# A change to a kernel

A Trainium2 kernel in Tile. Each change is traced through the code before it is run; then its result is given, and at the end why.

## The inputs

From the reference program:

~~~python
kernel_name = 'mk_cond_seq_d1_seqx_r2_8b4419'
_drawn_inputs = setup_inputs
def setup_inputs(seed: int=0):
    np.random.seed(seed)
    _w = jnp.asarray
    def _rec_inputs():
        import jax
        import jax.numpy as jnp
        _rk = jax.random.key(seed)
        x = -0.0003929 + 0.9999 * jax.random.normal(jax.random.fold_in(_rk, 1), (4, 1024, 512), jnp.float32)
        _lenS = 1024 - jax.random.randint(jax.random.fold_in(_rk, 7), (4,), 0, max(1, 1024 // 4) + 1, jnp.int32)
        _lenS2 = 1024 - jax.random.randint(jax.random.fold_in(_rk, 8), (4,), 0, max(1, 1024 // 4) + 1, jnp.int32)
        cond_256 = -0.0209273 + 1.04763 * jax.random.normal(jax.random.fold_in(_rk, 11), (4, 128), jnp.float32)
        return (x, cond_256)
    x, cond_256 = _rec_inputs()
    def _L0_cond_setup():
        import jax, jax.numpy as jnp
        import numpy as np
        EPS = 1e-06
        def act_quant(x):
            scale = 127.0 / jnp.clip(jnp.max(jnp.abs(x), axis=-1, keepdims=True), 1e-05, None)
            return jnp.clip(jnp.round(x * scale), -128.0, 127.0) / scale
        def weight_quant(w):
            scale = 1.0 / jnp.clip(jnp.mean(jnp.abs(w)), 1e-05, None)
            return jnp.clip(jnp.round(w * scale), -1.0, 1.0) / scale
        key = jax.random.key(seed)
        k0, k1, k2, k3, k4 = jax.random.split(key, 5)
        B, S, D, FF, C = (4, 2048, 512, 2048, 128)
        return {'x': jax.random.normal(k0, (B, S, D), jnp.float32), 'cond': jax.random.normal(k1, (B, C), jnp.float32), 'norm_w': jax.random.normal(k2, (D, C), jnp.float32) * 0.02, 'up_w': jax.random.normal(k3, (2 * FF, D), jnp.float32) * 0.02, 'down_w': jax.random.normal(k4, (D, FF), jnp.float32) * 0.02}
    _L0_cond_all = _L0_cond_setup()
    _L0_cond_in = {k: v for k, v in _L0_cond_all.items() if k in ('norm_w', 'up_w', 'down_w')}
    del _L0_cond_all
    return {'x': x, 'cond_256': cond_256, 'L0_cond_norm_w': _L0_cond_in['norm_w'], 'L0_cond_up_w': _L0_cond_in['up_w'], 'L0_cond_down_w': _L0_cond_in['down_w']}
def setup_inputs(seed=0):
    import zlib
    import numpy as np
    out = dict(_drawn_inputs(seed))
    spreads = {}
    factors = {}
    for name, (base, spread) in spreads.items():
        noise = np.random.default_rng([zlib.crc32(name.encode()), seed]).standard_normal(out[name].shape)
        drawn = base * np.exp(spread * noise) if base else spread * noise
        out[name] = jnp.asarray(drawn.astype(out[name].dtype))
    for name, factor in factors.items():
        out[name] = (out[name] * factor).astype(out[name].dtype)
    return out
~~~

## The kernel

This version passes the check below. Parts that the changes do not touch are left out, as marked.

~~~python
from contextlib import ExitStack
from itertools import islice, zip_longest
import concourse.bass as bass
import concourse.tile as tile
from concourse import bass_isa, mybir
from concourse.masks import make_identity
from concourse._compat import with_exitstack
F32 = mybir.dt.float32
F16 = mybir.dt.float16
BF16 = mybir.dt.bfloat16
F8 = mybir.dt.float8e4
I32 = mybir.dt.int32
# ... lines 13 to 39 left out
):
    nc = tc.nc
    PE, ACT, DVE, POOL, SP = nc.tensor, nc.scalar, nc.vector, nc.gpsimd, nc.sync
    B, S, D = x.shape
    C = cond.shape[1]
    FF = down_w.shape[1]
    TOK = 512
# ... lines 47 to 49 left out
    NJ = FF // P
    xf = x.flatten_outer_dims()
    of = out.flatten_outer_dims()
    xv = xf.rearrange("(b h a r) d -> b a r h d", b=B, h=2, a=NA)
    cpool = ctx.enter_context(tc.tile_pool(name="const", bufs=1))
    sm = ctx.enter_context(tc.tile_pool(name="small", bufs=2))
    wpool = ctx.enter_context(tc.tile_pool(name="work", bufs=2))
# ... lines 57 to 82 left out
    for n in (1, 2, 4, 8, 16):
        DVE.tensor_scalar(col[:, n : 2 * n], col[:, :n], float(n), None, ALU.add)
# ... lines 85 to 128 left out
    def bank(tag, bufs, shape=None, name=None):
# ... lines 130 to 165 left out
    def cond_largest(b0, b1):
        v = scT[:, :, b0:b1]
        if b0 == 0:
            DVE.tensor_scalar(v, v, 1.0, None, ALU.add)
# ... lines 170 to 174 left out
    def cond_over(mx, b0, b1, tag):
        pm = bank(tag, {"po": 3}.get(tag, 2), [B, P], f"pm_{b0}")[: b1 - b0]
# ... lines 177 to 195 left out
    def cond_spread(dg, b0, b1, tag):
        n = b1 - b0
        pd = bank(tag, {"po": 3}.get(tag, 2), [P, B], f"pd_{b0}")[:, :n]
# ... lines 199 to 231 left out
    def wn(j):
        if j in W_HERE:
            return R[:, 1, W_HERE[j] : W_HERE[j] + 2 * D].rearrange("p (t d) -> p t d", t=2)
        return H[:, W_EARLY.get(j, W_SLOT[j % 3])]
# ... lines 236 to 243 left out
    def row_place(j):
        return H[:, ROW_SLOT.get(j, 15 + j % 2)]
    def w_largest(j, t0=0, t1=2):
        t = slice(t0, t1)
        am = sm.tile([P, 2], F32, name=f"wam_{j}_{t0}", tag="wam")[:, t]
        if j >= BY_SUM:
            for n in range(2):
                jk = row_place(j).bitcast(F16)[:, n, :D]
                ACT.activation(
                    jk, wn(j)[:, n], AF.Abs, scale=0.5 / W_UP, accum_out=am[:, n : n + 1]
                )
            return am
        DVE.tensor_reduce(am, wn(j)[:, t], AX.X, ALU.max, apply_absolute_value=True)
        return am
    def w_factor_steps(j, am, t0=0, t1=2):
        t = slice(t0, t1)
        if j >= BY_SUM:
            DVE.tensor_tensor(w_pow[:, :, 0].bitcast(I32), am.bitcast(I32), emask, ALU.bitwise_and)
            yield
            DVE.tensor_reduce(sw[:, j], w_pow, AX.X, ALU.max)
        else:
            pow2_floor(am)
            yield
            DVE.scalar_tensor_tensor(sw[:, j, t], am, 2.0**-100, undo_up[:, t], ALU.max, ALU.mult)
# ... lines 268 to 274 left out
    def w_factor(j, am, t0=0, t1=2):
        in_turn(w_factor_steps(j, am, t0, t1))
    def w_range(j, t0=0, t1=2):
        w_factor(j, w_largest(j, t0, t1), t0, t1)
    def w_gain(j):
        if j < 3:
            DVE.tensor_tensor(sg0[:, j, :], sw[:, j, :], dx[:, 0:1].to_broadcast([P, 2]), ALU.mult)
        elif j % 2 == 0 or j == NJ - 1:
            c = slice(j - 1, j + 1)
            ACT.activation(sg0[:, c], sw[:, c], AF.Copy, scale=dx[:, 0:1])
    ROWS = 2
    LATE = 6
    def w_scale(j, ts=(1, 0), eng=None):
        eng = eng or (ACT if j >= ROWS else POOL)
        for t in ts:
            w, r = wn(j)[:, t], iv[j][:, t : t + 1]
            if eng is ACT:
                ACT.activation(w, w, AF.Copy, scale=r)
# ... lines 293 to 338 left out
    def s_sum(j, n, eng=POOL):
        v = wn(j).rearrange("p t (n f) -> p t n f", n=2)
        a11, a12, a21, a22 = v[:, 1, 0], v[:, 1, 1], v[:, 0, 0], v[:, 0, 1]
        o, m, l, op = (
            (0, a21, a22, ALU.add), (2, a11, a21, ALU.subtract),
# ... lines 344 to 360 left out
    def s_low(j, n, eng=POOL):
# ... lines 362 to 421 left out
        jk = wpool.tile([P, HF], BF16, name=f"djk_{n}", tag="gm" if n >= D_HERE else "sc", bufs=1)
        ACT.activation(jk, d_part(n), AF.Abs, accum_out=wsum[:, n : n + 1])
    def d_total():
        DVE.tensor_reduce(wmean, wsum, AX.X, ALU.add)
        POOL.partition_all_reduce(wmean, wmean, P, bass_isa.ReduceOp.add)
# ... lines 427 to 438 left out
    def d_round(n):
        ACT.activation(dn[n], dn[n], AF.Copy, scale=wsc, bias=MAGIC)
# ... lines 441 to 456 left out
    def rsqrt(ssq, rs, eng=POOL):
        eng.tensor_scalar(ssq, ssq, 1.0 / D, EPS, ALU.mult, ALU.add)
        POOL.tensor_tensor(rs, ssq, neghalf[:, : rs.shape[-1]], ALU.pow)
    class Tokens:
        def __init__(self, b, a, at=None, nx_at=None):
            self.b, self.a = b, a
            if at is None:
                if b == 1 and a % 2:
                    v = wpool.tile([P, 2 * TOK], F32, name=f"xa_{b}_{a}", tag="am", bufs=1)
# ... lines 466 to 469 left out
            else:
                v = h_slots(at, 2)
# ... lines 472 to 492 left out
        def scale(self, sc, h):
# ... lines 494 to 496 left out
            else:
                ACT.activation(xn, xn, AF.Copy, scale=r)
                POOL.tensor_tensor(xn, xn, sc, ALU.mult)
        def sum(self, n, eng=POOL):
            xn, xt = self.xn, self.xt
            b11, b21 = xn[:, 0, :HALF], xn[:, 0, HALF:]
            b12, b22 = xn[:, 1, :HALF], xn[:, 1, HALF:]
            o, m, l, op = (
                (3, b22, b12, ALU.subtract), (1, b12, b11, ALU.subtract),
                (2, xt[:, 3], b11, ALU.add), (0, b21, xt[:, 2], ALU.subtract),
            )[n]
            eng.tensor_tensor(xt[:, o], m, l, op)
        def scale_and_sum(self, sc):
            for h in range(2):
                self.scale(sc, h)
            for n in range(4):
                self.sum(n)
# ... lines 514 to 557 left out
    def product(c, g, ps, start, stop, n0=0, n1=6):
# ... lines 559 to 561 left out
        for n, (w, l, k) in list(enumerate(TERMS))[n0:n1]:
# ... lines 563 to 567 left out
    def plain(j, t, h, ps):
# ... lines 569 to 574 left out
        for n, (w, l, k) in enumerate(terms):
# ... lines 576 to 580 left out
    def t0_whole(m, k0, h, eng=DVE):
        v = XP[:, :, k0 : k0 + 2, h * TOK : (h + 1) * TOK]
        eng.tensor_tensor(TMP[m], v[:, 0], v[:, 1], ALU.add)
# ... lines 584 to 607 left out
    def half_gelu(j, h):
        t1 = wpool.tile([P, TOK], F32, name=f"g_{j}_{h}", tag="t1")
        ACT.activation(t1, halves[j, h][0], AF.Gelu, scale=gain(j, 1))
        halves[j, h].append(t1)
    def half_value(j, h):
        tag = ("po", 3) if j == WHOLE and not h else ("E", 2)
        halves[j, h].append(bank(*tag, name=f"pv_{j}_{h}"))
# ... lines 615 to 618 left out
    def plain_first(between):
# ... lines 620 to 625 left out
        for n, (t, w, l, k) in enumerate(order):
# ... lines 627 to 635 left out
        ACT.activation(t1, ps[1], AF.Gelu, scale=gain(0, 1))
        DVE.scalar_tensor_tensor(h_half(0, 0), ps[0], gain(0, 0), t1, ALU.mult, ALU.mult)
    live = {}
    class Slot:
# ... lines 640 to 642 left out
        def first(self):
            if self.g == LAST * NJ + TWO.stop:
# ... lines 645 to 666 left out
        def second_gelu(self):
            self.t1 = wpool.tile([P, TOK], F32, name=f"t1_{self.g}", tag="t1")
            ACT.activation(self.t1, self.B, AF.Gelu, scale=gain(self.g, 1))
# ... lines 670 to 677 left out
        def gate_sum(self):
            DVE.tensor_tensor(self.t2, self.E, self.t2, ALU.add)
        def gate_gelu(self):
            ACT.activation(self.t2, self.t2, AF.Gelu, scale=gain(self.g, 1))
        def value(self):
            product(6, self.g, self.A, False, True)
        def value_sum(self):
            DVE.tensor_tensor(self.v, self.A, self.v, ALU.add)
# ... lines 686 to 690 left out
    LAST = B - 1
# ... lines 692 to 711 left out
    def two_load(c, m):
        r, n = two_raw(c, m), PLACE[c]
        for i in range(2):
            j = block(LAST * NJ + 2 * m + i)
# ... lines 716 to 720 left out
    def two_tokens(c, eng):
        f, o = two["f"], two["T", c]
        t = t_view(LAST)[:, :, c]
        v = [t[:, :, n].rearrange("p a k t -> p k a t") for n in range(2)]
        b11, b12, b21, b22 = (f[:, n] for n in range(4))
        def whole():
            w = f.rearrange("p (k h) t -> p k (h t)", k=2).rearrange("p k (a t) -> p k a t", t=P)
            eng.tensor_tensor(w, v[0], v[1], ALU.add)
        def sums():
            eng.tensor_tensor(b22, b22, b12, ALU.subtract)
            eng.tensor_tensor(b12, b12, b11, ALU.subtract)
            eng.tensor_tensor(b11, b22, b11, ALU.add)
            eng.tensor_tensor(b21, b21, b11, ALU.subtract)
# ... lines 734 to 737 left out
        return whole, sums, high, low
    def two_weights(c, m):
# ... lines 740 to 743 left out
        w = g.rearrange("p (j k) f -> p j (k f)", j=2)
        def sums():
            POOL.tensor_tensor(w, r[:, :, 0], r[:, :, 1], ALU.add)
            POOL.tensor_tensor(a11, a11, a21, ALU.subtract)
            POOL.tensor_tensor(a21, a21, a22, ALU.add)
            POOL.tensor_tensor(a22, a22, a11, ALU.subtract)
            POOL.tensor_tensor(a12, a12, a22, ALU.subtract)
        def split():
            ACT.copy(o[:, :, 0], g)
            POOL.tensor_tensor(o[:, :, 1], g, o[:, :, 0], ALU.subtract)
        return sums, split
    class Inner:
        def __init__(self, c, m, Z, out, uv):
            self.c, self.m, self.Z, self.out = c, m, Z, out
            self.u, self.v = uv[:, 0], uv[:, 1]
        def weight(self, name, w):
            if name in IN_W:
                return two["W", self.c][:, IN_W.index(name), w]
            r = two_raw(self.c, self.m)[:, int(name[1]) - 1, w]
            return r.rearrange("p (k f) -> p k f", k=2)[:, int(name[2]) - 1]
        def tokens(self, name, l):
            if name in IN_T:
                v = two["T", self.c][:, IN_T.index(name), l]
                return v.rearrange("p (a t) -> p a t", t=P)
            h, k = int(name[2]) - 1, int(name[1]) - 1
            return t_view(LAST)[:, 2 * h : 2 * h + 2, self.c, l, k, :]
        def product(self, a, b, bank, half, start=False):
            o = bank[:, half * HALF : (half + 1) * HALF].rearrange("p (a t) -> p a t", t=P)
            for n, (w, l) in enumerate(((1, 0), (0, 1), (0, 0))):
                PE.matmul(
                    o, self.weight(a, w), self.tokens(b, l), start=start and n == 0, stop=n == 2,
                    skip_group_check=True,
                )
        def first(self):
            self.product("A11", "B11", self.Z, 1, True)
            self.product("S3", "T3", self.Z, 0, True)
        def first_copy(self):
            m1 = self.Z[:, HALF:].rearrange("p (y o) -> p y o", y=1).to_broadcast([P, 2, HALF])
            ACT.copy(self.out.rearrange("p (y o) -> p y o", y=2), m1)
            ACT.copy(self.v, self.Z[:, :HALF])
        def second(self):
            self.product("A22", "T4", self.Z, 0)
            self.product("S2", "T2", self.out, 1)
            self.product("A12", "B21", self.out, 0)
        def second_copy(self):
            ACT.copy(self.u, self.out[:, HALF:])
        def third(self):
            self.product("S1", "T1", self.out, 1)
        def lower_left(self, o):
            DVE.tensor_tensor(o[:, :HALF], self.Z[:, :HALF], self.u, ALU.add)
        def lower_right(self, o):
# ... lines 795 to 801 stand in the diff
        live[g + 1] = o
        run, ran = even, odd
        more = m + 1 < TWO.stop // 2
        w0 = two_weights(0, m + 1) if more else (nothing,) * 2
        w4 = two_weights(4, m + 1) if more else (nothing,) * 2
        e.A = po_bank(f"A_{g}")
        z4 = po_bank(f"Z4_{g}")
        z0 = po_bank(f"Z0_{g}")
        e.E = bank("E", 2, name=f"E_{g}")
        o.A = bank("A", 2, name=f"A_{g + 1}")
        o.v = wpool.tile([P, TOK], F32, name=f"v_{g + 1}", tag="v")
        uv = wpool.tile([P, 2, HALF], F32, name=f"uv_{g}", tag="t1")
        p0 = Inner(0, m, z0, e.A, uv)
        p4 = Inner(4, m, z4, e.E, two["uv", 4])
        p0.first()
        p4.first()
        p0.first_copy()
        p4.first_copy()
        prev.gate()
        prev.gate_sum()
        run("x")
        p0.second()
        p4.second()
        w0[0]()
        p0.second_copy()
        p4.second_copy()
        if more:
            two_load(4, m + 1)
        p0.third()
        p0.lower_left(o.A)
        p0.lower_right(o.A)
        prev.third(0, 3)
        p4.third()
        p4.lower_left(o.v)
        p4.lower_right(o.v)
        prev.gate_gelu()
        p0.fourth()
        prev.third(3, 6)
        e.first_copy()
        w0[1]()
        p4.fourth()
        w4[0]()
        prev.value_out()
        prev.third_out()
        run("y")
        e.fifth()
        e.fifth_copy()
        e.v = two["v"]
        ACT.copy(e.v, e.E)
        e.second()
        e.second_gelu()
        run("z")
        e.value()
        e.value_sum()
        o.first_copy()
        if m + 2 < TWO.stop // 2:
            two_load(0, m + 2)
        even("loads")
        e.gate()
        e.gate_sum()
        ran("x")
        o.fifth()
        o.fifth_copy()
        o.E = bank("E", 2, name=f"E_{g + 1}")
        ACT.copy(o.E, o.v)
        e.gate_gelu()
        e.value_out()
        w4[1]()
# ... lines 870 to 876 stand in the diff
        o.value_sum()
        ran("z")
        odd("loads")
    def slot(
        g, x=nothing, y=nothing, z=nothing, early=nothing, mid=(nothing,) * 3, late=nothing
    ):
        up = g < B * NJ
        prev = live.pop(g - 1, None)
        if up:
            cur = live[g] = Slot(g)
            cur.first()
            cur.first_copy()
            early()
            cur.fourth()
            cur.fourth_copy()
            cur.second()
            cur.second_gelu()
        prev.third()
        prev.third_out()
        x()
        if up:
            cur.fifth()
            cur.fifth_copy()
        mid[0]()
        y()
        prev.gate()
        prev.gate_sum()
        mid[1]()
        prev.gate_gelu()
        if up:
            cur.value()
            cur.value_sum()
        mid[2]()
        prev.value_out()
        late()
        z()
    def pair_max(b, i, h):
        v = h_slots(b * NJ + 2 * i, 2)[:, :, h].rearrange("p j t -> p t j")
        m = m_view(b, h)
        if i == 0:
            return [lambda: DVE.tensor_reduce(m, v, AX.X, ALU.max, apply_absolute_value=True)]
        gm = []
        def largest():
            gm.append(wpool.tile([P, TOK], F32, name=f"gm_{b}_{i}_{h}", tag="gm", bufs=1))
            DVE.tensor_reduce(gm[0], v, AX.X, ALU.max, apply_absolute_value=True)
        return [largest, lambda: DVE.tensor_tensor(m, m, gm[0], ALU.max)]
    ready = sm.tile([P, 1], F32, name="ready", bufs=1)
    DVE.memset(ready, 0.0)
    def get_ready():
        POOL.partition_all_reduce(ready, ready, P, bass_isa.ReduceOp.max)
    def am_tile(b):
        return wpool.tile([P, 2 * TOK], F32, name=f"am_{b}", tag="am", bufs=1)
    def token_max(b, h, am):
        c = slice(h * TOK, (h + 1) * TOK)
        POOL.partition_all_reduce(am[:, c], m_view(b, h), P, bass_isa.ReduceOp.max)
    def token_scale(h, am):
        c = slice(h * TOK, (h + 1) * TOK)
        yield 0.5, lambda: DVE.tensor_scalar(
            am[:, c], am[:, c], 1e-5, 1.0 / 127.0, ALU.max, ALU.mult
        )
        def part(n):
            c = slice(n * P, (n + 1) * P)
            return lambda: DVE.reciprocal(am[:, c], am[:, c])
# ... lines 940 to 942 left out
    def token_row(h, am):
        few = sm.tile([P, TOK // FOLD], F32, name=f"few_{h}", tag="few")[:FOLD]
        v = am[0:1, h * TOK : (h + 1) * TOK]
# ... lines 946 to 948 left out
        row = wpool.tile([P, TOK], F32, name=f"row_{h}", tag="gm", bufs=1)[0:1]
# ... lines 950 to 953 left out
    def token_spread(b, h, row, am):
        c = slice(h * TOK, (h + 1) * TOK)
        POOL.partition_broadcast(am[:, c], row, P)
        SP.dma_start(out=am_dram[b : b + 1, c], in_=row)
    def token_turn(b, am, h0=0, h1=2):
        c = slice(h0 * TOK, h1 * TOK)
        SP.dma_start(out=am_dram[b : b + 1, c], in_=am[0:1, c])
# ... lines 961 to 968 left out
    def grid_of(b, i, h):
        g = b * NJ + 2 * i
        lo, hi = sorted((block(g), block(g + 1)))
# ... lines 972 to 974 left out
    def quant_scale(b, i, h, s, eng=DVE):
        v, _ = grid_of(b, i, h)
        r = s[:, h * TOK : (h + 1) * TOK].rearrange("p (o t) -> p o t", o=1)
        eng.tensor_tensor(v, v, r.to_broadcast([P, 2, TOK]), ALU.mult)
    def quant_round(b, i, h):
        v, q = grid_of(b, i, h)
        DVE.tensor_scalar(q, by_tile(v), MAGIC, MAGIC, ALU.add, ALU.subtract)
    def quant_up(b, i, h):
        v, _ = grid_of(b, i, h)
        ACT.activation(v, v, AF.Copy, bias=MAGIC)
    def quant_down(b, i, h):
        v, q = grid_of(b, i, h)
        ACT.activation(q, by_tile(v), AF.Copy, bias=-MAGIC)
# ... lines 988 to 1005 left out
    def down_end(b, h, a, po, xr, dq, c=slice(None), eng=SP):
        n = h * NA + a
        DVE.scalar_tensor_tensor(xr, po, dq[:, n : n + 1], xr, ALU.mult, ALU.add)
        eng.dma_start(out=of[rows_of(b, h, a), c], in_=xr)
    class Pair:
# ... lines 1011 to 1017 left out
        def sum1(self, place):
            self.s[1] = place.bitcast(BF16)
            DVE.tensor_tensor(self.s[1], self.part(1, 0), self.part(1, 1), ALU.add)
        def sums(self, place2=None, place4=None):
            a11, a12, a21 = self.part(0, 0), self.part(0, 1), self.part(1, 0)
            self.s[2] = place2.bitcast(F16) if place2 is not None else self.part(0, 0, F16)
            self.s[4] = place4.bitcast(F16) if place4 is not None else self.part(0, 1, F16)
            DVE.tensor_tensor(a21, a11, a21, ALU.subtract)
            DVE.tensor_tensor(self.s[2], self.s[1], a11, ALU.subtract)
            DVE.tensor_tensor(self.s[4], a12, self.s[2], ALU.subtract)
            self.s[3] = a21
# ... lines 1029 to 1045 left out
        def third(self, xrs, dq, now=True):
# ... lines 1047 to 1051 left out
            self.apart = not now
            if now:
# ... lines 1054 to 1071 left out
        def onto(self, h, v, c):
            n = h * NA + self.a
            xr = self.xrs[h][:, c]
            DVE.scalar_tensor_tensor(xr, v, self.dq[:, n : n + 1], xr, ALU.mult, ALU.add)
# ... lines 1076 to 1096 left out
    def rsqrt_root(n, m):
        z = sm.tile([P, m], F32, name=f"newton_{n}", bufs=1)
        ACT.activation(z, ssq0[:, n : n + m], AF.Sqrt, scale=1.0 / D, bias=eps)
        return z
    def rsqrt_steps(n, m, z):
# ... lines 1102 to 1105 left out
        DVE.tensor_scalar(ms, t, 1.0 / D, EPS, ALU.mult, ALU.add)
# ... lines 1107 to 1111 left out
        DVE.scalar_tensor_tensor(y, z, 1.5, y, ALU.add, ALU.mult)
    def first_scale(n, eng):
        r = rs0[:, n : n + 1]
        if eng is ACT:
            ACT.activation(X0[:, n], X0[:, n], AF.Copy, scale=r)
# ... lines 1117 to 1122 left out
    def first_high(h, k, pt):
        c = slice(h * TOK, (h + 1) * TOK)
        ACT.activation(XP[:, 0, k, c], pt, AF.Copy, scale=scT[:, k, 0:1])
# ... lines 1126 to 1165 left out
    am = w_largest(0, 1, 2)
    root = rsqrt_root(2, 2)
    factor = w_factor_steps(0, am, 1, 2)
# ... lines 1169 to 1239 left out
    def keep(name, f):
        def go(*at):
            made[name] = f(*at)
        return go
    def range_of(j):
        ams[j] = w_largest(j)
    def lm(i, h, n):
        if n == 0:
            made["m", i, h] = pair_max(0, i, h)
# ... lines 1249 to 1251 left out
    T0_SUMS = [
        lambda: t0_sum(3, 3, 1, ALU.subtract), lambda: t0_sum(1, 1, 0, ALU.subtract),
        lambda: t0_sum(0, 3, 0, ALU.add), lambda: t0_sum(2, 2, 0, ALU.subtract),
# ... lines 1255 to 1258 left out
    BOTH = (POOL, DVE)
    STEPS = {
# ... lines 1261 to 1282 left out
        "t_root": lambda a: toks[a].root(), "t_scale": lambda a, h: toks[a].scale(made["sc"], h),
        "t_sum": lambda a, n, e=0: toks[a].sum(n, BOTH[e]), "t_high": lambda a, n: toks[a].high(n),
        "t_low": lambda a, n: toks[a].low(DVE, n), "t_turn": lambda a, n: toks[a].turn(n),
        "max": lm, "o_whole": lambda m, k, h: t0_whole(m, k, h, POOL),
# ... lines 1287 to 1297 left out
    def take(steps):
        for step in steps.split():
            name, *at = step.split(".")
            STEPS[name](*map(int, at))
# ... lines 1302 to 1342 left out
        slot.9.6 w_gain.12 t_high.1.1 slot.9.7 slot.8.5 w_scale.12.0 slot.8.10 slot.9.11 slot.9.8 s_spill.10.0
        slot.9.12 rows_low.11 slot.9.9 max.3.0.1 slot.8.13 s_sum.11.0 s_sum.11.2 s_high.11.0 s_low.11.0.1
        t_low.1.1 s_sum.11.3 s_high.11.1 slot.8.14 slot.10.0 slot.10.1 s_turn.10.0 w_scale.12.1 t_high.1.0
        slot.10.2 max.2.1.0 slot.8.11 rows_high.12 s_spill.10.2 slot.8.8 s_turn.10.1 slot.8.12 slot.10.4
        slot.10.6 s_spill.8.1 slot.8.9 s_turn.11.0 slot.10.5 slot.9.15 s_sum.12.0 t_sum.1.3 s_sum.12.2.1
        slot.10.3 t_sum.1.1 t_high.1.2 s_low.11.1 s_spill.9.1 s_high.12.0 max.2.1.1 t_square.2.1 rows_low.12
        t_low.1.0 t_low.1.2 slot.10.13 slot.10.14 s_spill.11.0 max.3.1.0 slot.10.10 rows_turn.11 s_low.12.0
        t_square.2.0 s_sum.12.3 t_root.2 slot.11.0 s_sum.12.1.1 slot.10.7 slot.11.1 slot.8.15 slot.10.8
        s_spill.11.2 slot.10.9 slot.11.6 s_high.12.1 w_range.13 slot.11.4 s_low.12.1 max.3.1.1 w_factor.13
        s_turn.11.1 slot.11.5 slot.11.2 slot.10.11 w_scale.13.1 rows_turn.12 slot.12.0 w_range.14 w_scale.13.0
        slot.11.3 t_scale.2.0 s_spill.11.1 slot.11.7 s_sum.13.0 s_turn.12.0 s_sum.13.2 rows_high.13 slot.11.13
        slot.11.10 t_scale.2.1 t_sum.2.1 t_sum.2.0.1 w_factor.14 w_load.15 w_gain.14 s_spill.10.1 s_sum.13.3
        s_spill.12.2 w_scale.14.0 slot.11.14 slot.12.1 slot.10.12 rows_low.13 slot.11.11 slot.11.12 slot.10.15
        slot.12.2 slot.12.4 s_turn.12.1 t_turn.1.1 t_turn.1.0 s_sum.13.1.1 slot.12.6 t_sum.2.2 rows_turn.13
        s_high.13.0 slot.12.5 slot.11.8 t_sum.2.3.1 w_scale.14.1 slot.11.15 slot.12.7 slot.12.13 rows_high.14
        s_spill.12.0 slot.11.9 slot.12.3 s_low.13.0 s_turn.13.0 s_sum.14.0.1 slot.13.0 w_range.15 w_factor.15
        gains s_high.13.1 w_scale.15.0 s_low.13.1 slot.12.14 slot.12.10 max.4.0.0 s_sum.14.1.1 slot.13.1
        s_sum.14.2 s_high.14.0 s_sum.14.3 slot.13.2 slot.13.3 max.4.0.1 s_low.14.0.1 t_turn.1.2 t_high.2.2
        slot.13.4 slot.13.5 rows_low.14 slot.12.8 s_turn.13.1 w_scale.15.1 s_high.14.1 t_load.3 t_low.2.2
        t_high.2.0 s_low.14.1 slot.13.10 t_high.2.1 slot.12.9 s_turn.14.0 rows_high.15 slot.13.13 slot.13.6
        rows_turn.14 s_spill.12.1 t_square.3.0 t_square.3.1 slot.12.11 t_low.2.0 t_turn.2.0 slot.13.7 slot.13.14
        s_sum.15.0.1 s_sum.15.2.1 s_high.15.0 rows_low.15 slot.12.12 slot.12.15 slot.13.8 w_gain.15 s_sum.15.1.1
        t_root.3 slot.14.0 s_low.15.0 s_turn.14.1 t_scale.3.0 t_scale.3.1 t_sum.3.0 slot.14.2 slot.14.1
        slot.14.4 slot.14.6 t_sum.3.1.1 slot.14.5 slot.13.9 t_high.3.0 t_low.3.0 slot.13.11 slot.14.13 t_low.2.1
        slot.14.3 rows_turn.15 s_sum.15.3 slot.14.14 slot.15.0 s_high.15.1 max.5.0.0 t_sum.3.2 max.5.0.1
        t_turn.2.2 slot.14.10 slot.14.11 t_sum.3.3 slot.14.7 t_high.3.2 slot.15.1 s_turn.15.0 slot.14.8
        t_turn.2.1 slot.15.2 slot.14.12 t_low.3.2 s_low.15.1 slot.14.15 t_high.3.1 t_turn.3.0 max.4.1.0
        s_turn.15.1 t_turn.3.2 slot.13.12 t_low.3.1 slot.15.4 max.4.1.1 slot.14.9 max.5.1.0 t_turn.3.1 d_fetch.0
        d_fetch.4 slot.15.5 slot.15.3 max.5.1.1 slot.15.6 d_fetch.1 slot.15.13 slot.15.14 d_fetch.2 slot.13.15
        max.6.1.0 max.6.1.1 slot.15.7 s_spill.3.2 d_fetch.3 s_spill.14.0 max.6.0.0 s_spill.2.2 d_fetch.5
        max.6.0.1
    """
    plain_first({6: second_part, 16: second_slot})
    take(FIRST_BATCH)
    PIECES = [
        (0, 0), (0, 1), (1, 0), (1, 1), (2, 0), (2, 1), (3, 1), (4, 1), (5, 1), (6, 1), (7, 1),
        (3, 0), (4, 0), (5, 0), (6, 0), (7, 0),
    ]
    BY_VECTOR = {(0, 0), (0, 1), (1, 0), (4, 0), (6, 0), (7, 0), (7, 1)}
    MORE = {(2, 1), (3, 1), (5, 0), (4, 1), (3, 0)}
    DOWN = {10: 0, 11: 1, 12: 2, 13: 3}
    SLOT_US = 9.07
    PAIR_US = 6.2 - 5.1
    D_SUM_AT = {(1, 9): ((0,), (2,)), (1, 10): ((1, 3), ())}
    D_SUM_US = 2.3
    OWN_US = 3.0
    KEPT_US = {7: 3.0, 8: 3.0}
    class Filler:
        def __init__(self):
            self.items = []
        def add(self, slot, cost, f, due=None):
# ... lines 1394 to 1405 stand in the diff
                    continue
                del self.items[n]
                budget -= cost
                f(now)
            return budget
    AFTER = {"x": "y", "y": "z"}
    def after(now, n=1):
        j, p = now
        for _ in range(n):
            j, p = (j, AFTER[p]) if p in AFTER else (j + 1, "x")
        return j, p
    def add_pair(dve, act, b, i, h, at, then=None):
        steps = pair_max(b, i, h)
        for n, f in enumerate(steps):
            def go(now, f=f, last=n == len(steps) - 1):
                f()
                if last and then:
                    then(now)
# ... lines 1424 to 1458 stand in the diff
            v = wpool.tile([P, 2, D], F32, name="sq_0", tag="xn", bufs=1)
            u = wpool.tile([P, 4, HALF], F32, name="sr_0", tag="xt", bufs=1)
            u = u.rearrange("p n d -> p (n d)")
            spare.append(u[:, D:])
            return v[:, 0], v[:, 1], u[:, :D]
        if a == 1:
            v = wpool.tile([P, C_ALL, 2, HALF], F16, name="sq_1", tag="nx", bufs=1)
            v = v.rearrange("p c l d -> p (c l d)").bitcast(F32)
            return [v[:, n * D : (n + 1) * D] for n in range(3)]
# ... lines 1468 to 1481 stand in the diff
        dve, act = Filler(), Filler()
        if b > 1:
            gains(b)
        am = am_tile(b - 1)
        dq = state[b - 1] = sm.tile([P, 2 * NA], F32, name=f"dq_{b}", tag="dq")
        if b == 1:
            for at, f, n in D_LATE:
                act.add(at, 1.1, lambda now, f=f, n=n: f(n))
        last_pair = NJ // 2 - 1
        for h in range(2):
            add_pair(
                dve, act, b - 1, last_pair, h, (0, "xz"[h]),
                lambda now, h=h: token_max(b - 1, h, am),
            )
        for h in range(2):
            for cost, f in token_scale(h, am):
# ... lines 1498 to 1512 stand in the diff
            steps[2, "x"] = [(fs[2], (0, 1.06))]
        if b + 1 < B:
            sc = []
            steps[3, "z"] = [(lambda b=b, sc=sc: sc.append(cond_load_scale(b + 1)), (0, 0))]
            steps[5, "z"] = [(lambda b=b, sc=sc: cond_bring(b + 1, sc[0]), (0.4, 0))]
            p0 = b * NJ + 12
            plan = [
                (None, p0, ((6, "z"), (7, "x"), (7, "y"), (9, "y"), (10, "x"), (10, "z"))),
                (p0 + 4, None, ((9, "y"), (10, "x"), (10, "y"), (11, "y"), (12, "x"), (12, "x"))),
                (None, None, ((10, "y"), (11, "x"), (11, "y"), (13, "x"), (13, "y"), (13, "z"))),
                (p0 + 2, p0 + 4, ((9, "z"), (12, "x"), (12, "y"), (14, "x"), (14, "y"), (14, "z"))),
            ]
            for a, (at, nx_at, places) in enumerate(plan):
                def make(a=a, at=at, nx_at=nx_at, b=b):
                    toks[a] = Tokens(b + 1, a, at, nx_at)
                    toks[a].load()
                fs = [
                    make,
                    lambda a=a: toks[a].norm(),
                    lambda a=a, sc=sc: toks[a].scale_and_sum(sc[0]),
                    lambda a=a: toks[a].high(),
                    lambda a=a: toks[a].low(DVE),
                    lambda a=a: toks[a].turn(),
                ]
                costs = ((0, 0), (0, 1.6), (0, 1.5), (0, 2.1), (2.6, 0), (0, 0))
                for place, f, c in zip(places, fs, costs):
                    steps.setdefault(place, []).append((f, c))
        def step(j):
            nonlocal bring_dq
            g = b * NJ + j
            in_pair = in_two(g)
            xrs = pair = None
            down = b + 1 < B and j in DOWN
            if down:
                pair, a = pairs[j], DOWN[j]
                xrs = [down_load(b - 1, h, a) for h in range(2)]
            early_sums, late_sums = D_SUM_AT.get((b, j), ((), ()))
# ... lines 1550 to 1578 stand in the diff
                if p == "x":
# ... lines 1580 to 1586 stand in the diff
                if b + 1 == B and j == 0:
                    two_tokens(0, POOL)[2]()
                if b + 1 == B and j == TWO.start - 1:
                    two_weights(0, TWO_1)[1]()
                    two_weights(4, TWO_1)[0]()
                if down:
                    pair.first([po_bank(f"po_{b}_{a}_{n}") for n in range(3)])
                    pair.sums(None, h_slots(g)[:, 0, 1])
                d_sums(early_sums)
            def next_pair():
                if b + 1 < B and j + 1 in DOWN:
                    pairs[j + 1] = Pair(b - 1, DOWN[j + 1])
                    pairs[j + 1].sum1(h_slots(g + 1)[:, 0, 0])
            def more_sums():
                next_pair()
                d_sums(late_sums)
            mid = [nothing] * 3
            if j + 1 == min(DOWN):
                mid[0] = more_sums
            if b + 1 == B and j == TWO.start - 1:
                mid[0] = lambda: (two_load(0, TWO_1 + 1), two_weights(4, TWO_1)[1]())
            if down:
                mid = [
                    lambda: (next_pair(), pair.third(xrs, dq, b == 1), d_sums(late_sums)),
                    pair.fourth,
                    lambda: (loads(), pair.fifth()),
                ]
            def loads():
                if NJ + KEPT <= g + 2 < B * NJ:
                    s_load_x(g + 2)
                if NJ + KEPT <= g + 1 < B * NJ:
# ... lines 1618 to 1626 stand in the diff
                bring_dq = token_undo(b - 1, dq)
            if j == 6 + 2 * (b + 1 == B):
                bring_dq()
            if b + 2 == B and j == NJ - 1:
                two_places()
                for c in (0, 4):
                    two_load(c, TWO_1)
                for f in two_tokens(0, POOL)[:2]:
                    f()
            if j == NJ - 1:
                get_ready()
            elif b == 1 and j == 0:
                get_ready()
            if in_pair:
                return run
            slot(g, lambda: run("x"), lambda: run("y"), lambda: run("z"), early, mid)
            if not down:
                loads()
            if b + 1 == B and j == 1:
                two_weights(0, TWO_1)[0]()
            if b + 1 == B and j == 2:
                two_tokens(4, POOL)[3]()
            return None
        bring_dq = None
        j = 0
# ... lines 1652 to 1661 stand in the diff
    b = B - 1
    am = am_tile(b)
    dq = sm.tile([P, 2 * NA], F32, name="dq_end", tag="dq")
    last = NJ // 2 - 1
    XO = SXY.rearrange("p s c w f -> p (s c w f)").bitcast(F32)
    OLD_AT = {(0, 1): 1792, (1, 1): 2304, (0, 2): 2816, (1, 2): 0, (0, 3): 512}
    old_x = {}
    def old_load(h, a):
        if (h, a) in OLD_AT:
            at = OLD_AT[h, a]
            xr = XO[:, at : at + D]
            SP.dma_start(out=xr, in_=xf[rows_of(b - 1, h, a), :])
        else:
            xr = down_load(b - 1, h, a)
        old_x[h, a] = xr
    old = [pairs[a] for a in range(3)] + [Pair(b - 1, 3)]
    spare.append(XO[:, 1024 : 1024 + D])
    def old_banks(a):
        if a % 2 == 0:
            return [po_bank(f"po_{b}_{a}_{n}") for n in range(3)]
        if a == 3:
            k3 = bank("E", 2, name=f"po_{b}_{a}_2")
            return [bank(t, 2, name=f"po_{b}_{a}_{n}") for n, t in enumerate("AE")] + [k3]
        return [bank(t, 1 if t == "B" else 2, name=f"po_{b}_{a}_{t}") for t in "BAE"]
    def old_first(a):
        old[a].first(old_banks(a))
    def old_third(a):
        old[a].third([old_x[h, a] for h in range(2)], state[b - 1])
    for at in ((0, 0), (1, 0), (0, 1), (1, 1), (0, 2)):
        old_load(*at)
    old_first(0)
    def half_max(h):
        for f in pair_max(b, last, h):
            f()
        token_max(b, h, am)
    def first_half():
        half_max(0)
        few = token_row(0, am)
        old_third(0)
        old_first(1)
# ... lines 1702 to 1707 stand in the diff
        token_spread(b, 0, row, am)
    def half_steps(h):
        for i in range(NJ // 2):
            yield lambda i=i: quant_scale(b, i, h, am)
            if i in ((1, 4, 7) if h else (2, 7)):
                yield lambda i=i: quant_round(b, i, h)
            else:
                def rounds(i=i):
                    quant_up(b, i, h)
                    quant_down(b, i, h)
                yield rounds
    XR = R[:, (b - 1) % 2, 0 : 2 * NA * D].rearrange("p (n d) -> p n d", d=D)
    def last_loads():
        for n in range(2 * NA):
            SP.dma_start(out=XR[:, n], in_=xf[rows_of(b, n // NA, n % NA), :])
    work = list(half_steps(0))
    def do(*ns):
        for n in ns:
            work[n]()
    slot(B * NJ, x=first_half, mid=(nothing, lambda: (old_first(2), do(0)), nothing))
    for at in ((1, 2), (0, 3)):
        old_load(*at)
    old_load(1, 3)
    old[1].fourth()
    do(1, 2)
    old_third(2)
    quant_up(b, 1, 0)
    old[1].fifth()
    old_first(3)
    do(4)
    half_max(1)
    few = token_row(1, am)
    quant_down(b, 1, 0)
    old[2].fourth()
    old_third(3)
    do(5)
    old[2].fifth()
    do(6)
    old[3].fourth()
    row = token_fold(1, few)
    do(7, 8)
    token_spread(b, 1, row, am)
    last_loads()
    do(*range(9, 16))
    work = list(half_steps(1))
    bring_dq = [token_undo(b, dq, 0, 1)]
    for h in range(2):
        if h == 0:
            pos = [po_bank(f"po_end_0_{a}") for a in range(3)] + [bank("E", 2, name="po_end_0_3")]
        else:
            pos = [bank(t, 1 if t == "B" else 2, name=f"po_end_1_{n}") for n, t in enumerate("ABEA")]
        ys = [2] * (NA - 1) + [1 if h else 2]
        cut = NJ - 4
        for j in range(0, cut, 2):
            for a in range(NA):
                down_mm(b, h, a, pos[a][:, : HALF * ys[a]], (j, j + 1), 0, ys[a])
            if h == j == 0:
                old[3].fifth()
# ... lines 1766 to 1770 left out
        work = []
        if h == 0:
            bring_dq.append(token_undo(b, dq, 1, 2))
# ... lines 1774 to 1784 left out
def kernel(**inputs):
# ... lines 1786 to 1792 left out
    for name in _INS:
        a = _np.ascontiguousarray(inputs[name])
        arrays[f"in_{name}_dram"] = a
        args.append(nc.dram_tensor(f"in_{name}_dram", a.shape, _mybir.dt.from_np(a.dtype), kind="ExternalInput").ap())
    for i, (shape, dtype) in enumerate(_OUTS):
        dt = _mybir.dt.from_np(_np.dtype(dtype))
        args.append(nc.dram_tensor(f"out_{i}_dram", shape, dt, kind="ExternalOutput").ap())
# ... lines 1800 to 1804 left out
~~~

## The check

Each version is built for the chip and then run in the instruction-level simulator with its race detector on. The run must end, and the outputs must be finite and agree with the reference within bounds. A version can fail by a data race, a semaphore race, a deadlock, NaN or inf, wrong values, a read of memory that it has not written, or a refusal by the build. The simulator fills memory that was never written with NaN and refuses most reads of bytes that still belong to an earlier tile. Tile gives a tile its slot at its first write; tiles of one tag take their slots in the order in which the code first writes them, while other ready work may be reordered; a deadlock over slots is found when the kernel is built.

## Change 1, to the kernel above

~~~diff
--- before.py
+++ after.py
@@ -795,7 +795,7 @@
             DVE.tensor_tensor(o[:, HALF:], self.out[:, HALF:], self.v, ALU.add)
         def fourth(self):
             self.product("S4", "B22", self.out, 1)
-    def two_slots(g, even, odd, sums):
+    def two_slots(g, even, odd):
         m = g % NJ // 2
         prev = live.pop(g - 1)
         e, o = Slot(g), Slot(g + 1)
@@ -870,7 +870,6 @@
         o.second()
         o.second_gelu()
         ran("y")
-        sums()
         e.third()
         e.third_out()
         o.value()
@@ -1394,12 +1393,10 @@
             self.items.append((slot, cost, f, due))
         def run(self, now, budget):
             n = 0
-            must = sum(1 for m, item in enumerate(self.items) if now in [i[3] for i in self.items[m:]])
             while n < len(self.items):
                 slot, cost, f, due = self.items[n]
                 assert due is None or now <= due, (now, due)
-                must -= 1
-                if slot > now or (cost > budget and must < 0):
+                if slot > now or (cost > budget and due != now):
                     n += 1
                     if slot <= now:
                         break
@@ -1424,35 +1421,17 @@
             dve.add(at, 1.25 if n == 0 else 0.72, go)
     def add_pieces(dve, act, b, s, pieces, at):
         by_vector = BY_VECTOR if b else BY_VECTOR | MORE
-        if b + 2 == B:
-            by_vector, pieces = {(0, 0), (0, 1), (6, 0), (7, 0)}, sorted(pieces)
-        def rounds(i, h, at, end):
-            act.add(at, 1.05, lambda now: quant_up(b, i, h), end)
-            act.add(at, 1.05, lambda now: quant_down(b, i, h), end)
         for i, h in pieces:
-            if b + 2 == B and (i, h) in BY_POOL:
-                j = BY_POOL[i, h]
-                by_pool.setdefault(j, []).append(lambda i=i, h=h: quant_scale(b, i, h, s, POOL))
-                rounds(i, h, (j + 1, "x"), (2 * i + 3 - h, "xz"[h]) if i < 6 else (14, "y"))
-                continue
             slot = min(2 * i + 2, min(DOWN) - (2 if h else 1))
-            end = (slot, "z" if (i, h) in by_vector else "x"), (slot, "y")
-            if b + 2 == B:
-                slot = min(2 * i + 3, 13)
-                end = ((slot, "x"), (slot, "y")) if h == 0 else ((slot - 1, "z"), (slot, "x"))
-                if (i, h) in by_vector:
-                    end = end[1:]
-                if i == 0:
-                    end = ((2, "z"), (3, "y"))[h : h + 1]
-            def go(now, i=i, h=h, end=end):
+            def go(now, i=i, h=h, slot=slot):
                 quant_scale(b, i, h, s)
                 if (i, h) in by_vector:
                     quant_round(b, i, h)
                 else:
-                    act.add(after(now), 1.05, lambda now: quant_up(b, i, h), end[-1])
-                    act.add(after(now), 1.05, lambda now: quant_down(b, i, h), end[-1])
+                    act.add(after(now), 1.05, lambda now: quant_up(b, i, h), (slot, "y"))
+                    act.add(after(now), 1.05, lambda now: quant_down(b, i, h), (slot, "y"))
             cost = 1.29 + (0.8 if (i, h) in by_vector else 0)
-            dve.add(((at, (3, "x")) + ((4, "y"),) * 6)[i] if b + 2 == B else at, cost, go, end[0])
+            dve.add(at, cost, go, (slot, "z" if (i, h) in by_vector else "x"))
     spare = []
     def old_places(a):
         if a == 0:
@@ -1468,14 +1447,44 @@
         v = h_slots(B * NJ, 2).rearrange("p s h t -> p (s h) t")
         spare.append(v[:, 3])
         return [v[:, n] for n in range(3)]
-    SUMS_AT = {13: (2,), 14: (0,), 15: (1,)}
     def old_sums(a):
         pairs[a] = Pair(B - 2, a)
         places = old_places(a)
         pairs[a].sum1(places[0])
         pairs[a].sums(*places[1:])
-    BY_POOL = {(2, 1): 4, (3, 1): 6, (4, 1): 8, (5, 1): 8, (6, 1): 10, (7, 1): 10}
-    by_pool = {}
+    def largest(i, h, am):
+        for f in pair_max(LAST, i, h):
+            f()
+    def whole_piece(i, h, am):
+        quant_scale(LAST - 1, i, h, am)
+        quant_round(LAST - 1, i, h)
+    f_of = {
+        "max": largest,
+        "piece": whole_piece,
+        "scale": lambda i, h, am: quant_scale(LAST - 1, i, h, am, POOL),
+        "up": lambda i, h, am: quant_up(LAST - 1, i, h),
+        "down": lambda i, h, am: quant_down(LAST - 1, i, h),
+        "old": lambda a, h, am: old_sums(a),
+    }
+    TWO_PLAN = [
+        (2, "x", "piece", (0, 0)), (2, "z", "piece", (0, 1)),
+        (3, "x", "piece", (1, 0)), (3, "z", "max", (0, 0), (0, 1)), (3, "z", "scale", (1, 1)),
+        (4, "y", "piece", (2, 0)), (5, "x", "max", (1, 0)), (5, "z", "max", (1, 1)),
+        (6, "y", "piece", (3, 0)), (7, "x", "max", (2, 0)), (7, "z", "max", (2, 1)),
+        (8, "y", "piece", (4, 0)), (9, "x", "max", (3, 0)), (9, "z", "max", (3, 1)),
+        (10, "y", "piece", (5, 0)), (11, "x", "max", (4, 0)), (11, "z", "max", (4, 1)),
+        (12, "y", "piece", (6, 0)), (13, "x", "max", (5, 0)), (13, "z", "piece", (7, 0)),
+        (14, "", "old", (0, 0)), (14, "z", "old", (2, 0)),
+        (15, "", "old", (1, 0)), (15, "x", "max", (5, 1)), (15, "z", "max", (6, 0)),
+        (5, "x", "scale", (2, 1), (3, 1)), (7, "x", "scale", (4, 1), (5, 1)),
+        (9, "x", "scale", (6, 1)), (11, "x", "scale", (7, 1)),
+        (5, "x", "up", (1, 1)), (5, "x", "down", (1, 1)),
+        (7, "x", "up", (2, 1)), (7, "x", "down", (2, 1)), (7, "y", "up", (3, 1)),
+        (9, "x", "down", (3, 1)), (9, "x", "up", (4, 1)), (9, "y", "down", (4, 1)),
+        (11, "x", "up", (5, 1)), (11, "x", "down", (5, 1)), (11, "y", "up", (6, 1)),
+        (13, "x", "down", (6, 1)), (13, "x", "up", (7, 1)), (13, "y", "down", (7, 1)),
+    ]
+    PLAN = {}
     state = {}
     bring_dq = None
     for b in range(1, B):
@@ -1498,15 +1507,20 @@
                 dve.add((1, "x"), cost, lambda now, f=f: f())
             if b == 1 and h == 0:
                 dve.add((1, "z"), 0.2, lambda now: d_mean())
-        add_pieces(dve, act, b - 1, am, PIECES, (2, "x"))
-        for i in range(NJ // 2 - 1):
+        if b == LAST:
+            for (j, p, what, *at) in TWO_PLAN:
+                for i, h in at:
+                    PLAN.setdefault((j, p), []).append(lambda f=f_of[what], i=i, h=h, am=am: f(i, h, am))
+        else:
+            add_pieces(dve, act, b - 1, am, PIECES, (2, "x"))
+        for i in range(NJ // 2 - 1) if b < LAST else ():
             for h in range(2):
                 add_pair(dve, act, b, i, h, (2 * i + 3, "x"))
         steps = {}
         pairs = {}
         if b == 1:
             steps[1, "z"] = [(d_total, (0.1, 0))]
-        if b + 1 == B:
+        if b == LAST:
             fs = two_tokens(4, DVE)
             steps[0, "y"] = [(two_tokens(0, DVE)[3], (1.25, 0))]
             steps[1, "z"] = [(fs[0], (1.25, 0)), (fs[1], (1.7, 0))]
@@ -1550,29 +1564,19 @@
             left = SLOT_US + PAIR_US * down - OWN_US + (0.6 if b == 1 else 0.4)
             more = D_SUM_US * len(late_sums) + 0.7 * (j + 1 == min(DOWN) and b + 1 < B)
             left -= D_SUM_US * len(early_sums) + more
-            if b + 1 == B:
-                left -= 3.2 * len(SUMS_AT.get(j, ()))
             if b + 1 < B:
                 left -= KEPT_US.get(j, 0)
             mine = {p: [sum(c[e] for _, c in steps.get((j, p), ())) for e in range(2)] for p in "xyz"}
             left -= sum(mine[p][0] for p in "xyz")
             act_left = {"x": 2.7, "y": 2.2 if down or b == 1 and j in (0, 1, 3, 4, 5, 6) else 1.1, "z": 0}
-            caps = {}
-            if in_pair:
-                left = 100.0
-                caps = {"x": 0.8, "y": 1.3, "z": 2.0} if j % 2 == 0 else {"x": 2.6, "y": 0, "z": 2.0}
-                act_left = {"x": 1.1, "y": 0, "z": 0} if j % 2 == 0 else {"x": 2.2, "y": 2.2, "z": 0}
             def run(p):
                 nonlocal left
                 if p == "loads":
                     loads()
                     return
+                for f in PLAN.get((j, p), ()) if b == LAST else ():
+                    f()
                 if in_pair:
-                    if p == "x":
-                        for f in by_pool.get(j, ()):
-                            f()
-                    dve.run((j, p), caps[p])
-                    act.run((j, p), act_left[p])
                     return
                 for f, _ in steps.get((j, p), ()):
                     f()
@@ -1580,7 +1584,7 @@
                     cap = min(left, 3.9 - 1.2 * (j in (1, 2)) - mine["x"][0] - (0 if down else mine["y"][0] + more))
                     left -= cap - dve.run((j, p), cap)
                 elif p == "z":
-                    left = dve.run((j, p), 9.0 if g + 1 == B * NJ else left)
+                    left = dve.run((j, p), left)
                 if p != "z":
                     act.run((j, p), act_left[p] - mine[p][1])
             def early():
@@ -1618,9 +1622,8 @@
                     s_load_y(g + 1)
                 for f, n in D_MOVES.get(j, ()) if b == 1 else ():
                     f(n)
-            if b + 1 == B and not in_pair:
-                for a in SUMS_AT.get(j, ()):
-                    old_sums(a)
+            for f in PLAN.get((j, ""), ()) if b == LAST else ():
+                f()
             if j == 4:
                 token_turn(b - 1, am)
             if j == 5 + (b + 1 == B):
@@ -1652,10 +1655,7 @@
         while j < NJ:
             run = step(j)
             if run is not None:
-                def sums(j=j):
-                    for a in SUMS_AT.get(j + 1, ()):
-                        old_sums(a)
-                two_slots(b * NJ + j, run, step(j + 1), sums)
+                two_slots(b * NJ + j, run, step(j + 1))
                 j += 1
             j += 1
         assert not act.items and not dve.items, (b, dve.items, act.items)
@@ -1702,6 +1702,7 @@
         old[0].fourth()
         old[3].sum1(spare[0])
         row = token_fold(0, few)
+        largest(last - 1, 1, am)
         old_third(1)
         old[0].fifth()
         old[3].sums(*spare[1:])
~~~

### Trace

1. The hunks in order.
 - `two_slots` loses its `sums` argument and the call after `ran("y")`.
 - `Filler.run` loses `must`; only an item with `due == now` may exceed its budget.
 - `add_pieces` loses its `b + 2 == B` branches and `BY_POOL`. It touches H blocks through `grid_of`, and `am`.
 - `SUMS_AT` goes. `largest`, `whole_piece`, `f_of`, `TWO_PLAN` and `PLAN` come. They touch H, `m_view`, the "gm" tag (bufs=1), and "xn", "xt", "nx" through `old_places`.
 - For `b == LAST` the plan replaces `add_pieces` and the `add_pair` loop.
 - `run(p)` now executes `PLAN[(j, p)]` first; pair slots no longer run the fillers. The special 9.0 budget goes.
 - `(j, "")` entries run in the body of `step`, before `slot`.
 - `first_half` gains `largest(last - 1, 1, am)`.

2. Does the plan cover every piece? B=4, LAST=3, NJ=16, so i is 0..7. "piece" covers (0,0), (0,1) and (1..7,0). "scale", "up" and "down" each list (1..7,1). At (5,x) the order is max (1,0), scale (2,1) and (3,1), up (1,1), down (1,1), and the scale of (1,1) came at (3,z). At (9,x) come scale (6,1), down (3,1), up (4,1); at (13,x) down (6,1), up (7,1); at (13,y) down (7,1). Each scale precedes its up, and each up its down.

3. Does every maximum appear once, after its data? i=0 is at (3,z), after `prev.value_out()` for slot 1 inside slot 2. i=1 is at (5,x) and (5,z); slot 3 is `prev` of pair 4/5 and writes before `run("y")` of the even slot. i=2 at (7,x) follows slot 5's output in pair 6/7 likewise. (5,1) and (6,0) are at (15,x) and (15,z), with slot 13 finished inside slot 14. (6,1) is the new line in `first_half`, and i=7 is in `half_max`. For h=0 everything precedes `token_max(b, 0, am)`; for h=1 the new line precedes `half_max(1)`. The set is whole.

4. The old sums: (14,"") runs a=0, (14,z) a=2, (15,"") a=1. The last pieces are (7,1) down at (13,y) and (7,0) at (13,z), so all come before slot 14. `spare` is now [u half, `v[:, 3]`, XO] rather than [`v[:, 3]`, u half, XO]. Each holds 512 float32 columns (u is 4*HALF wide with the upper D taken), so `sum1(spare[0])` and `sums(*spare[1:])` still get three places of the right size.

5. Is a batch-2 block overwritten before its later rounding? (2,1) now rounds at (7,x), where the removed due was (6,z). The removed vector rule for i=1, h=1 allowed rounding until (5,x), the same offset 2i+3. The map behind `block` and `h_slots` is left out, so nothing more can be shown; no printed line overwrites these blocks there.

6. The "gm" tag in `first_half`: `row = token_fold(0, few)` precedes `largest`, whose `gm` tile needs the same single slot, while `token_spread(b, 0, row, am)` reads `row` later. Is this a cycle? The spread needs `row` and `am[:, 0:512]` and runs on POOL and SP. Neither needs the new maximum, which goes only to `m_view(b, 1)`. The reduce on DVE can be held while `old[3].sums` and the spread go ahead as ready work. No wait leads from the spread back to the reduce, so no cycle is shown.

7. Engines: the scale on POOL is a `tensor_tensor` on H and `am`, both in SBUF; the Trainium skill's PSUM page forbids that engine only PSUM. `quant_up` and `quant_down` are ACT operations as before.

8. Names: the plan loop rebinds `j`, `p`, `i`, `h` at the level of the `b` loop. `j = 0` follows before the slots, and `step` has its own parameter `j`. The lambdas bind `f`, `i`, `h`, `am` by default arguments. The `am` at that point is `am_tile(b - 1)`, the right one for the pieces.

9. Is `am` ready when the first piece reads it? `quant_scale` multiplies by `am`, which must have passed `token_scale`: a clamp and division by 127, then `DVE.reciprocal` in 128-column parts. Those items still enter through `dve.add((1, "x"), cost, ...)`, without a due. Previously the pieces stood behind them in the same list, and `must` forced everything ahead of a due piece. Now `PLAN[(2, "x")]` runs before `dve.run` of that place, so the first half must be finished within slot 1.

10. Budget of slot 1 at b=3: `left` = 9.07 - 3.0 + 0.4 = 6.47. `steps[1, "z"]` takes 1.25 + 1.7 = 2.95, leaving 3.52. At x the cap is min(3.52, 3.9 - 1.2) = 2.7, and z gets the rest. Slot 0 cannot help, since the items open at (1,x). The first half needs 0.5 plus four parts (512/128), so each part may cost at most about 0.75.

11. What does a part cost? The `yield` for the parts is in lines 940 to 942, left out. The Trainium skill's VectorE page describes Reciprocal as an iterative divide with a repeat count of 8. If that makes 8 cycles per element, 128 columns take 128 * 8 / 0.96 GHz, about 1.07 us. The cutting into parts, and the folding of a row into `few`, fit a slow reciprocal. At about 1.1, slot 1 fits 0.5 + 1.1 + 1.1 = 2.7 at x and nothing at z, with 0.82 left.

12. Consequence at that cost: at (2,x) the piece (0,0) multiplies columns 0..511 while only 0..255 hold reciprocals; 256..511 still hold max/127. At (2,z) the piece (0,1) comes before that place's `dve.run`. The (2,x) cap is 2.7 - 1.06 = 1.64, one more part, so none of the second half is scaled. Tile orders these accesses as the code writes them, so there is no race and no unwritten byte: finite, wrongly scaled values are rounded. The later reciprocals repair `am` but not the pieces.

13. Does the ordinary path contradict this cost? At b=2 the cost 1.1 lets slot 1 do two parts at x, then two parts and the next clamp at z. Slot 2 does the four remaining parts, and both pieces due at (2,z) are forced by `due != now`. No assertion fires, so the cost is consistent with the printed code. All scale items also drain in slots 2 and 3 at b=3, so the final assertion stays silent.

14. Weighing: coverage, maxima and spare places close. The slot on "gm" is held only by the spread of step 6. The loss is the order between `token_scale` in the filler and the piece at (2,x); whether it bites depends on the hidden part cost, which must be at most about 0.75 for the first half and 0.5 for (0,1). The divide's repeat count makes a larger one likelier. The forecast is wrong values, with a fair share left for a cheaper cost and a pass.

Verdict before the run: it gives wrong values (chance of passing: 42 in 100).

### Result

The version deadlocked.

~~~text
DeadlockException: Deadlock detected!
Tile gm_3_6_1_6278 (needed by I-6279, InstTensorReduce from kernel.py::920) is waiting for a slot of tag 'gm' of pool 'work' (bufs=1); all of that tag's slots are held by row_0_6274.
If the tiles on a line above must be live at the same time, raise bufs= for their tag or give some of them another tag.
  line 1801, in kernel: with _tile.TileContext(nc) as tc:
~~~

## Trying a fix

The message says that `gm_3_6_1_6278`, the temporary of the maximum for b=3, i=6, h=1, needs a slot of tag "gm" for the `DVE.tensor_reduce` in `pair_max`. That tag has bufs=1, and `row_0_6274` holds the slot. Only the new line `largest(last - 1, 1, am)` in `first_half` makes this pair. It stands after `row = token_fold(0, few)` and before `token_spread(b, 0, row, am)`, where the broadcast and the DMA still read `row`. The slot is thus asked for before its holder's last readers are coded. Step 6 saw the overlap but counted on the spread going ahead; the build did not get there. A repair can keep the two lives apart. The maximum needs nothing from `row`, so it can stand before the fold; its temporary then ends with a DVE operation, and no later reader of `row` is involved. The other printed fold, for h=1, has no "gm" tile before its spread.

~~~diff
--- before.py
+++ after.py
@@ -1702,6 +1702,6 @@
         old[0].fourth()
         old[3].sum1(spare[0])
+        largest(last - 1, 1, am)
         row = token_fold(0, few)
-        largest(last - 1, 1, am)
         old_third(1)
         old[0].fifth()
~~~

The temporary of (6,1) is now written and read before `row` takes the slot, and it still precedes `half_max(1)`, so the maximum over h=1 stays whole. No tile is added. The risk is what the deadlock hid: steps 9 to 12 leave open whether the reciprocals of `am` are finished when the plan runs piece (0,0) at (2,x), since their cost is left out. That could show as wrong values. Chance of passing: 66 in 100.

The patched version passed the check.

The pass confirms that the slot conflict is gone and that nothing it hid fails the check; the patched version was not run on a chip. For the check the patch cures the fault. The change stays whole, with all of `TWO_PLAN`. What it gives up is that the first write of `row` now waits for the last read of the maximum's scratch.

## Why change 1 failed

The rule comes from the message: with `bufs=1`, two tiles of one tag cannot be live together. A tile stays live until its last access, for `row` a read, and here the code asks for the slot again before it writes the reads that would free it. Being coded later does not by itself stop the spread from going ahead. Which edge keeps it behind the waiting reduce is not printed, so step 6 could not rely on that freedom.

Before the change no printed line between `row = token_fold(0, few)` and `token_spread(b, 0, row, am)` took a tile of this tag. The maximum of pair 6, half 1, came through `add_pair` in the loop over `range(NJ // 2 - 1)`, and `assert not act.items and not dve.items` required it to have run before `first_half` was reached.

On a chip. The build stops while the instructions are being ordered, so no program exists and nothing reaches a chip.

The trace in hindsight. Step 6 went wrong. It found the right pair and tag, then closed it with "The reduce on DVE can be held while `old[3].sums` and the spread go ahead as ready work". That freedom was assumed, not shown. The printed order was enough for suspicion: the first write of `row`, then a new "gm" tile, then `token_spread`, with `bufs=1`.

Steps 9 to 12 put the forecast on unfinished reciprocals at (2,"x"). The patched version has the same `TWO_PLAN` and the same slot 1, yet it passed, so its outputs agree with the reference within the check's bounds. The cost of about 1.1 per part in step 11 was a guess from the repeat count of Reciprocal, and step 13 showed only that the guess raised no assertion. Step 12 also miscounts the cap at (2,"x"): in `(fs[2], (0, 1.06))` the 1.06 is the ACT cost and the DVE cost is 0, and the cap subtracts only DVE costs, so it is 2.7, not 1.64. At a cost of 1.1 two more parts then fit there, not one, which completes the first half. The limit of 0.5 that step 14 gives for (0,1) rests on the same cap; with 2.7 it is about 0.63. Step 14 ranked that guess above the slot conflict.

To carry over. When a call is moved or added between a tile's first write and its last reader, list the tags the call allocates. A request for that same tag while live tiles hold all its slots, here one, can deadlock the build when the last reads that would free a slot are written after it. It is safe to count on those reads only if nothing that they need, and nothing that a fixed order keeps ahead of them on their engine, can be held behind the waiting request; otherwise write them before it, move the request ahead of the holder's first write, or, as the message puts it, raise `bufs=` for the tag or give one of the tiles another tag.
